# A change to a kernel

A Trainium2 kernel in Tile. Each change is traced through the code before it is run; then its result is given, and at the end why.

## The inputs

From the reference program:

~~~python
kernel_name = 'mk_rec_standalone_d1_rec_5d73a8'
def setup_inputs(seed: int = 0):
    np.random.seed(seed)
    _w = jnp.asarray
    def _rec_inputs():
        import jax
        import jax.numpy as jnp
        _rk = jax.random.key(seed)
        r_feat = -0.000292821 + 1.00034 * jax.random.normal(jax.random.fold_in(_rk, 1), (16384, 256), jnp.float32)
        r_bids = jax.random.randint(jax.random.fold_in(_rk, 2), (16384,), 0, 8, jnp.int32)
        return r_feat, r_bids
    r_feat, r_bids = _rec_inputs()
    def _L0_rec_setup():
        import jax, jax.numpy as jnp
        import numpy as np
        B = 8
        LMAX = 3072
        IN_DIM = 256
        RED = 8
        EPS = 1e-05
        NEG = -1000000000.0
        key = jax.random.key(seed)
        ks = jax.random.split(key, 8)
        N = 16384
        d = IN_DIM
        dqk = d // RED
        feat = jax.random.normal(ks[0], (N, d), jnp.float32)
        bids = jnp.sort(jax.random.randint(ks[1], (N,), 0, B)).astype(jnp.int32)
        s = 1.0 / np.sqrt(d)
        Wq = jax.random.normal(ks[2], (d, dqk), jnp.float32) * s
        Wk = jax.random.normal(ks[3], (d, dqk), jnp.float32) * s
        Wv = jax.random.normal(ks[4], (d, d), jnp.float32) * s
        Wt = jax.random.normal(ks[5], (d, d), jnp.float32) * s
        gamma = jnp.ones((d,), jnp.float32)
        beta = jnp.zeros((d,), jnp.float32)
        return {'feat': feat, 'bids': bids, 'Wq': Wq, 'Wk': Wk, 'Wv': Wv, 'Wt': Wt, 'gamma': gamma, 'beta': beta}
    _L0_rec_all = _L0_rec_setup()
    _L0_rec_in = {k: v for k, v in _L0_rec_all.items() if k in ('Wq', 'Wk', 'Wv', 'Wt', 'gamma', 'beta', )}
    del _L0_rec_all
    return {
        "r_feat": r_feat,
        "r_bids": r_bids,
        "L0_rec_Wq": _L0_rec_in["Wq"],
        "L0_rec_Wk": _L0_rec_in["Wk"],
        "L0_rec_Wv": _L0_rec_in["Wv"],
        "L0_rec_Wt": _L0_rec_in["Wt"],
        "L0_rec_gamma": _L0_rec_in["gamma"],
        "L0_rec_beta": _L0_rec_in["beta"],
    }
~~~

## The kernel

This version passes the check below. Parts that the changes do not touch are left out, as marked.

~~~python
from contextlib import ExitStack
import concourse.bass as bass
import concourse.tile as tile
from concourse import mybir
from concourse.bass import ds, ts
from concourse.masks import make_identity
from concourse._compat import with_exitstack
F32 = mybir.dt.float32
I32 = mybir.dt.int32
BF16 = mybir.dt.bfloat16
F16 = mybir.dt.float16
F8 = mybir.dt.float8e4
# ... lines 13 to 17 left out
P = 128
NB = 8
# ... lines 20 to 23 left out
CT = CH // P
CAP = (LMAX // CH + 1) * CH
FT = 6
FW = FT * P
LT = 3
# ... lines 29 to 43 left out
):
    nc = tc.nc
    N, D = feat.shape
    DQ = wq.shape[1]
    J = N // P
    DH = D // P
    assert J == P and N == P * J and DH == 2 and DQ == 32
    const = ctx.enter_context(tc.tile_pool(name="const", bufs=1))
    dram = ctx.enter_context(tc.tile_pool(name="dram", bufs=1, space=DRAM))
    FB = 19
    TR = -(-(N + NB + CH) // (P * FB)) * P * FB
    t_rows = dram.tile([TR, D], F32, name="t_rows")
    x_rows = dram.tile([TR, D], F32, name="x_rows")
    ident = const.tile([P, P], F32, name="ident")
    make_identity(nc, ident)
    ones = const.tile([P, P], F32, name="ones")
# ... lines 60 to 64 left out
    eps_t = const.tile([P, 1], F32, name="eps_t")
    nc.vector.memset(eps_t, EPS)
    ridx = const.tile([P, J], I32, name="ridx")
    with ExitStack() as att:
        keep = att.enter_context(tc.tile_pool(name="keep", bufs=1))
        n_bc = keep.tile([P, NB], F32, name="n_bc")
# ... lines 71 to 75 left out
        with ExitStack() as prep:
            pp = prep.enter_context(tc.tile_pool(name="prep", bufs=1))
            pps = prep.enter_context(tc.tile_pool(name="prep_ps", bufs=1, space=PSUM))
# ... lines 79 to 104 left out
            irow = pp.tile([P, P], F32, name="irow")
            iota_f(irow, [[1, P]], 0, 0, [P, P], "irow_i")
            pcol = pp.tile([P, 1], F32, name="pcol")
# ... lines 108 to 116 left out
            for m in range(DH):
                ps = pps.tile([P, D], F32, tag="w", name=f"ps_wvT{m}")
# ... lines 119 to 121 left out
            for h in range(DH):
                ps = pps.tile([P, D], F32, tag="w", name=f"ps_wvt{h}")
# ... lines 124 to 156 left out
            sel = pp.tile([NB, P], F32, name="sel")
# ... lines 158 to 190 left out
            def tmp(name):
                return pp.tile([P, J], F32, name=name)
            pos = tmp("pos")
            of_segment(pos, st_bc)
            nc.vector.tensor_sub(pos, tok, pos)
            below, above, neg, same = tmp("below"), tmp("above"), tmp("neg"), tmp("same")
# ... lines 197 to 215 left out
            cbeg = pp.tile([P, NB], F32, name="cbeg")
# ... lines 217 to 227 left out
            gbase = pp.tile([P, NB], F32, name="gbase")
# ... lines 229 to 254 left out
            for side, (a, c) in enumerate(((0, -LMAX), (LMAX - 1, -1))):
                at, at2 = tmp(f"at{side}"), tmp(f"at2{side}")
# ... lines 257 to 268 left out
            zrow = pp.tile([P, NB], F32, name="zrow")
# ... lines 270 to 284 left out
        seg = att.enter_context(tc.tile_pool(name="seg", bufs=1))
# ... lines 286 to 291 left out
        acc = seg.tile([P, CT, D], F32, name="acc")
        den = seg.tile([P, CT], F32, name="den")
        nmax = seg.tile([P, CT], F32, name="nmax")
        for b in range(NB):
# ... lines 296 to 349 left out
            with tc.tile_pool(name=f"psB{b}", bufs=2, space=PSUM) as psB:
                with tc.For_i(0, n_chunks) as qc:
# ... lines 352 to 355 left out
                    with tc.For_i(0, n_chunks) as kc:
                        for t in range(CT):
                            one = slice(t, t + 1)
# ... lines 359 to 379 left out
                            po = psB.tile([P, D], F32, tag="po", name=f"po{b}")
# ... lines 381 to 401 left out
    GT = 8
    fin = ctx.enter_context(tc.tile_pool(name="fin", bufs=1))
    io = ctx.enter_context(tc.tile_pool(name="io", bufs=3))
# ... lines 405 to 434 left out
    for g in range(J // GT):
        nc.vector.tensor_tensor(tt[g], tt[g], over_tokens(stat["mean"]), ALU.subtract)
        sq = io.tile([P, GT, D], F32, tag="y", name=f"sq{g}")
# ... lines 438 to 442 left out
    nc.vector.tensor_mul(stat["scale"], stat["scale"], gamma_bc)
# ... lines 444 to 449 left out
        nc.vector.tensor_tensor(y, tt[g], over_tokens(stat["scale"]), ALU.mult)
# ... lines 451 to 453 left out
ENGINES = ("PE", "ACT", "DVE", "POOL", "SP")
RINGS = {"POOL": 48, "SP": 40, "ACT": 16}
class Op:
    __slots__ = (
        "n", "eng", "emit", "dma", "when", "seq", "waits", "needed", "bit", "val",
        "know", "slot", "loose", "carrier", "quiet",
    )
class Program:
    def __init__(self, nc):
# ... lines 463 to 473 left out
        self.loose, self.done = nc.alloc_semaphore("of_rows"), nc.alloc_semaphore("groups_done")
# ... lines 475 to 477 left out
    def box(self, ap):
        name = ap.tensor.name
        pat = [tuple(x) for x in ap.ap]
        if name not in self.where:
            lo = ap.offset
            hi = lo + sum((n - 1) * s for s, n in pat) + 1
# ... lines 484 to 501 left out
    def op(self, eng, emit, reads=(), writes=(), dma=False, after=(), loose=False, quiet=False):
        o = Op()
        o.n = len(self.ops)
        o.eng, o.emit, o.dma, o.when = eng, emit, dma, self.when
# ... lines 506 to 538 left out
    def settle(self, o, deps):
        eng = o.eng
# ... lines 541 to 569 left out
        clock, mask = base
        clock = dict(clock)
        waits = []
        for d in sorted(dma_want, key=lambda x: -x.n):
            if not mask >> d.bit & 1:
                waits.append(d)
                mask |= 1 << d.bit
                clock, mask = self.merge((clock, mask), d.know)
        for e, (s, d) in sorted(want.items(), key=lambda x: -x[1][1].n):
            if clock.get(e, 0) < s:
                waits.append(d)
                clock[e] = s
                clock, mask = self.merge((clock, mask), d.know)
# ... lines 583 to 597 left out
    def register(self, eng, e, ap, hi, lo=0):
        def emit(x):
            self.regs[(eng, e)] = x.value_load(ap, min_val=lo, max_val=hi)
        self.op(eng, emit, [ap], [], quiet=True)
# ... lines 602 to 604 left out
        self.op(eng, emit, quiet=True)
    def values_of_waits(self):
# ... lines 607 to 627 left out
        done, at = set(), {e: 0 for e in ENGINES}
        moved = True
        while moved:
            moved = False
            for e, ops in order.items():
                while at[e] < len(ops) and all(d.carrier in done for d in ops[at[e]].waits):
# ... lines 634 to 636 left out
        for e, ops in order.items():
            assert at[e] == len(ops), (e, at[e], len(ops), [(d.eng, d.n) for d in ops[at[e]].waits])
        return order
    def run(self):
        nc = self.nc
        order = self.values_of_waits()
        sems = {e: nc.alloc_semaphore(f"at_{e}") for e in ENGINES}
# ... lines 644 to 648 left out
        held = [loose, *sems.values(), *(s for ring in rings.values() for s in ring)]
# ... lines 650 to 662 left out
        def stream(eng):
            ops = order[eng]
            def go(e):
                k = 0
                while k < len(ops):
# ... lines 668 to 672 left out
                    end = k
# ... lines 674 to 684 left out
            block.tensor(stream("PE"))
# ... lines 686 to 689 left out
        self.pg, self.when = pg, when
    def __enter__(self):
        self.old, self.pg.when = self.pg.when, self.when
    def __exit__(self, *_):
        self.pg.when = self.old
class Fast(Program):
    def given(self, e, k):
        return _Given(self, (e, k))
    def mm(self, out, lhsT, rhs, start=True, stop=True):
        return self.op(
            "PE", lambda e: e.matmul(out, lhsT, rhs, start=start, stop=stop, skip_group_check=True),
            [lhsT, rhs], [out],
        )
    def tr(self, out, in_, ident):
        return self.op("PE", lambda e: e.transpose(out, in_, ident), [in_, ident], [out])
    def act(self, out, in_, func, bias=0.0, scale=1.0):
        more = [x for x in (bias, scale) if not isinstance(x, (int, float))]
        return self.op(
            "ACT", lambda e: e.activation(out, in_, func, bias=bias, scale=scale), [in_, *more], [out]
        )
    def copy(self, eng, out, in_):
        if eng == "ACT":
            return self.op("ACT", lambda e: e.copy(out, in_), [in_], [out])
        return self.op(eng, lambda e: e.tensor_copy(out, in_), [in_], [out])
    def tt(self, out, a, b, op, eng="DVE"):
        return self.op(eng, lambda e: e.tensor_tensor(out, a, b, op), [a, b], [out])
    def ts(self, out, a, s1, op0, s2=None, op1=ALU.bypass, accum=None, eng="DVE"):
        more = [x for x in (s1, s2) if x is not None and not isinstance(x, (int, float))]
        outs = [out] if accum is None else [out, accum]
        return self.op(
            eng,
            lambda e: e.tensor_scalar(
                out, a, s1, s2, op0, op1, accum_out=accum, **({"saturate": False} if out.dtype == F8 else {})
            )
            if accum is not None
            else e.tensor_scalar(out, a, s1, s2, op0, op1),
            [a, *more], outs,
        )
# ... lines 728 to 737 left out
    def red(self, out, in_, op=ALU.add):
        return self.op("DVE", lambda e: e.tensor_reduce(out, in_, AX.X, op), [in_], [out])
    def scan(self, out, a, b):
        return self.op(
            "DVE", lambda e: e.tensor_tensor_scan(out, a, b, 0.0, ALU.mult, ALU.add), [a, b], [out]
# ... lines 743 to 747 left out
    def set(self, eng, out, value):
        return self.op(eng, lambda e: e.memset(out, value), [], [out])
# ... lines 750 to 757 left out
    def dma(self, queue, out, in_, after=()):
        return self.op(queue, lambda e: e.dma_start(out, in_), [in_], [out], dma=True, after=after)
    def gather(self, out, table, ind, n, track=True):
        return self.op(
            "POOL",
            lambda e: e.indirect_dma_start(
                out=out, out_offset=None, in_=table,
                in_offset=bass.IndirectOffsetOnAxis(ap=ind, axis=0), bounds_check=n - 1, oob_is_err=False,
            ),
            [ind, table] if track else [ind], [out], dma=True,
        )
    def put(self, table, ind, src, n):
        return self.op(
            "POOL",
            lambda e: e.indirect_dma_start(
                out=table, out_offset=bass.IndirectOffsetOnAxis(ap=ind, axis=0), in_=src,
                in_offset=None, bounds_check=n - 1, oob_is_err=False,
            ),
            [ind, src], [], dma=True, loose=True,
        )
def fast_path(nc, feat, bids, wq, wk, wv, wt, gamma, beta, out, bad):
    N, D = feat.shape
    DQ = wq.shape[1]
    J = N // P
    DH = D // P
    assert J == P and N == P * J and DH == 2 and DQ == 32
    GT = 8
# ... lines 785 to 796 stand in the diff
        h = nc.alloc_sbuf_tensor_at(name, shape, dtype, offset=off)
        pg.place(h, "SB", off, mybir.dt.size(dtype))
        return h
    def new(name, shape, dtype=F32):
        nonlocal end
        size = mybir.dt.size(dtype)
        for d in shape[1:]:
            size *= d
        plan.append((name, shape, dtype, end))
# ... lines 806 to 820 stand in the diff
    q[1], k[1] = new("q1", [P, FT * P]), new("k1", [P, 2, P])
    pa[1] = new("pa1", [P, FT, QA])
    at_values = end
# ... lines 824 to 827 left out
    at_before = end
    q[0], k[0] = new("q0", [P, FT * P]), new("k0", [P, 2, P])
    pa[0] = new("pa0", [P, FT, QA])
    at_lists = end
# ... lines 832 to 845 stand in the diff
    ecat = new("ecat", [P, 2, D])
    xl, tl = new("xl", [P, LT, D]), new("tl", [P, LT, D])
    eb = [new("eb0", [P, GT * P], BF16), new("eb1", [P, GT * P], BF16)]
    sel = at("sel", [P, FT, P], F32, addr(eb[0]))
    sel6 = at("sel6", [P, 2, P], F32, addr(eb[0]) + FT * P * 4)
# ... lines 851 to 893 stand in the diff
        for d in shape[1:]:
            size *= d
        h = at(name, shape, dtype, tmp_at)
        tmp_at += size + -size % 32
        assert tmp_at <= tmp_end
        return h
    wv_sb, wt_sb, wvT = tmp("wv_sb", [P, DH, D]), tmp("wt_sb", [P, DH, D]), tmp("wvT", [P, DH, D])
    zt = tmp("zt", [P, D])
    b_i, bs_i = (tmp(x, [P, J], I32) for x in ("b_i", "bs_i"))
    tri, onesb, sm, sa, sc_ = (
        tmp("tri", [P, P], BF16), tmp("onesb", [P, P], BF16), tmp("sm", [P, P]), tmp("sa", [P, P]),
# ... lines 905 to 908 left out
    nwi, wfl = tmp("nwi", [P, 2], I32), tmp("wfl", [P, 2])
    less, hit1, hit2, popc, stv, lowp = (
        tmp(x, [P, NB]) for x in ("less", "hit1", "hit2", "popc", "stv", "lowp")
    )
    graw = tmp("graw", [P, 2, 32])
    o3 = tmp("o3", [P, NB, J], BF16)
    m3, w3 = tmp("m3", [P, NB, J], BF16), tmp("w3", [P, NB, J])
    own_b = tmp("own_b", [P, J], BF16)
    b_f, tok, same, own = (tmp(x, [P, J]) for x in ("b_f", "tok", "same", "own"))
    lose, row = (tmp(x, [P, J]) for x in ("lose", "row"))
    pci = tmp("pci", [P, 1], I32)
# ... lines 920 to 930 stand in the diff
        pg.place(h, f"PS{i}", 0, 4)
        bank.append(h)
    ps_s, ps_o, ps_m = bank[0:4], bank[4:6], bank[6:8]
# ... lines 934 to 938 left out
    t_rows = nc.dram_tensor("t_rows", [NB * FW, D], F32, kind="Internal").ap()
    row_of = nc.dram_tensor("row_of", [N, 1], I32, kind="Internal").ap()
    edge_of = nc.dram_tensor("edge_of", [N], BF16, kind="Internal").ap()
# ... lines 942 to 973 left out
    pg.copy("DVE", wfl[:, 0:1], nwi[:, 0:1])
    pg.tt(wfl[:, 1:2], pcol[:], wfl[:, 0:1], ALU.subtract)
    pg.tt(wfl[:, 0:1], pcol[:], wfl[:, 0:1], ALU.add)
    for eng in ENGINES:
        pg.leave(eng)
    def blank(h):
        for b in bank[h]:
            pg.copy(
# ... lines 982 to 988 stand in the diff
    pg.set("POOL", reads_r[:], 0.0)
    pg.set("POOL", eps_t[:], EPS)
    pg.set("POOL", ones_n[:], 1.0 / N)
    pg.set("POOL", rdens[:], 1.0)
    pg.set("POOL", graw[:], 0.0)
    pg.set("POOL", acc[:], 0.0)
    for i in range(2):
        pg.set("POOL", vs[i][:, :, D : D + 1], 1.0)
# ... lines 997 to 1002 left out
    def prefix(lo, hi, ps=None):
        n = hi - lo
        ps = ps or nb()
# ... lines 1006 to 1013 left out
        def last_():
            up = min(hi, NB)
            pg.ts(armf[:, lo:up], n_bc[0:1, lo:up], 4.0 * P, ALU.is_ge)
            pg.stt(tiles_i[:, lo:up], n_bc[0:1, lo:up], 5.0 * P, armf[:, lo:up], ALU.is_ge, ALU.add)
        return first, then, last_
    def spread(e, ps=None, eng="ACT"):
# ... lines 1020 to 1022 left out
        pg.copy(eng, dl[:, e % 2, 0:J], b)
    def list_tests(e, T, part=None):
        if part != 1:
            pg.ts(ge[:, e % 2, 0 : T * P], it16[:, 0 : T * P], cbeg[:, e : e + 1], ALU.is_ge)
        if part == 0:
            return
        if e < NB:
            at_ = e * FT
            pg.ts(mask[:, at_ : at_ + T], rcol[:, 0:T], n_1[:, e : e + 1], ALU.is_ge, NEG, ALU.mult)
            pg.ts(reads_r[:, at_ : at_ + T], rcol[:, 0:T], n_bc[:, e : e + 1], ALU.is_lt)
# ... lines 1033 to 1056 stand in the diff
    def into_xT(h, lo, hi, src):
        pg.act(xT[:, h, lo:hi], src, AF.Identity, bias=negx[:, h : h + 1])
# ... lines 1059 to 1065 stand in the diff
        for t in range(4, 6):
# ... lines 1067 to 1073 stand in the diff
    def project(e, c):
        b = nb()
        lo, n = c * QA, (QA if c == 0 else QB)
        for t in (None,) if c == 0 else (4, 5):
            at0, w = (0, QA) if t is None else ((t - 4) * P, P)
            with present(e, t or 0):
                for h in range(DH):
                    pg.mm(
                        b[:, at0 : at0 + w], w4[:, h, :], xT[:, h, lo + at0 : lo + at0 + w],
                        start=(h == 0), stop=(h == DH - 1),
                    )
        qe, ke = q[e % 2], k[e % 2]
        with present(e, 4 * c):
            pg.act(qe[0:96, lo : lo + n], b[0:96, 0:n], AF.Identity, bias=cqk[0:96, :])
            pg.act(qe[96:P, lo : lo + n], b[0:32, 0:n], AF.Identity, bias=cqk[0:32, :])
            for t in range(n // P):
                g = 32 * t
                pg.copy("DVE", ke[g : g + 32, c, :], b[96:P, t * P : (t + 1) * P])
    def values(e, c, only=None):
        b = nb()
        for i in range(2):
            t = 2 * c + i
            with present(e, t):
                for h in range(DH):
                    pg.mm(
                        b[:, i * D : (i + 1) * D], xT[:, h, t * P : (t + 1) * P], wvt[:, h, :],
                        start=(h == 0), stop=(h == DH - 1),
                    )
        with present(e, 2 * c):
            pg.copy("ACT", vs[e % 2][:, 2 * c : 2 * c + 2, 0:D], b[:].rearrange("p (t d) -> p t d", t=2))
    def scores(e, c, tiles):
        qe, ke = q[e % 2], k[e % 2]
        def bank_of(t, lo, w):
            at0 = lo + (QB if t >= 4 and c == 1 else 0)
            return ps_s[t % 4][:, at0 : at0 + w]
        def product(t, lo, w):
            g = slice(32 * (t % 4), 32 * (t % 4) + 32)
            pg.mm(bank_of(t, lo, w), ke[g, t // 4, :], qe[g, c * QA + lo : c * QA + lo + w])
        if c == 0:
            for t in tiles:
                with present(e, t):
                    product(t, 0, QA)
            for t in tiles:
                with present(e, t):
                    m = e * FT + t
                    pg.act(pa[e % 2][:, t, :], bank_of(t, 0, QA), AF.Exp, bias=mask[:, m : m + 1])
            return
        with pg.given(e, 0):
            for t in range(5):
                product(t, 0, P)
        with pg.given(e, 1):
            for t in range(5):
                product(t, P, P)
            product(5, 0, QB)
        for k_, parts in ((0, [(t, 0, P) for t in range(5)]), (1, [(t, P, P) for t in range(5)] + [(5, 0, QB)])):
            with pg.given(e, k_):
                for t, lo, w in parts:
                    m = e * FT + t
                    pg.act(pb[:, t, lo : lo + w], bank_of(t, lo, w), AF.Exp, bias=mask[:, m : m + 1])
# ... lines 1133 to 1139 stand in the diff
                    start=(t == 0), stop=(t == 3),
# ... lines 1141 to 1154 stand in the diff
            pg.copy("ACT", spot[:], ones[:, 0:1])
        if u in (3, 5):
            lo, n = (0, 4) if u == 3 else (4, 2)
# ... lines 1158 to 1178 stand in the diff
    pg.scan(lm[:, 0, 0:J], ones[:], own0[:])
    first, then, last_ = prefix(0, 1)
    spread(0)
    for g in (1, 2):
        pg.copy("ACT", w4[:, :, g * DQ : (g + 1) * DQ], w4[:, :, 0:DQ])
    zero_rows(1)
# ... lines 1185 to 1191 stand in the diff
    h0()
    h1 = list_half(0, 1, ps_s[3])
    pg.tt(sm[:], sm[:], sc_[:], ALU.subtract)
    pg.tt(sm[:], sm[:], sa[:], ALU.add)
    sA, sB = ps_o
    pg.mm(sA[:, 0:NB], sm[:], less[:])
    pg.mm(sB[:, 256:257], sm[:], ones[:, 0:1])
    then()
    pg.ts(ident[:], irow[:], pcol[:], ALU.is_equal)
    pg.ts(popc[:, 0:1], sB[:, 256:257], 7.0, ALU.add, 0.5, ALU.mult)
    pg.ts(hit1[:], sA[:, 0:NB], popc[:, 0:1], ALU.is_equal)
# ... lines 1203 to 1209 stand in the diff
            pg.tr(b[:, h * P : (h + 1) * P], wv_sb[:, h, m * P : (m + 1) * P], ident[:])
        pg.copy("ACT", wvT[:, m, :], b[:, 0:D])
    def wv_wt(h):
        b = bank[2 + h]
        for m in range(DH):
            pg.mm(b[:, 0:D], wvT[:, m, h * P : (h + 1) * P], wt_sb[:, m, :], start=(m == 0), stop=(m == 1))
        pg.copy("ACT", wvt[:, h, :], b[:, 0:D])
    pg.mm(sA[:, 0:NB], sm[:], less[:])
# ... lines 1218 to 1232 left out
    def owners(e):
# ... lines 1234 to 1239 left out
        pg.scan(lm[:, e, 0:J], ones[:], own1[:])
    bx = [bank[0], bank[1]]
    def turned(t):
        for h in range(DH):
            pg.tr(bx[h][:, t * P : (t + 1) * P], xs[:, t, h * P : (h + 1) * P], ident[:])
    turned(0)
    for h in range(DH):
        pg.red(xsum[:, h : h + 1], bx[h][:, 0:P])
    pg.ts(negx[:], xsum[:], rc[:], ALU.mult, -1.0, ALU.mult)
    wv_wt(0)
# ... lines 1250 to 1256 stand in the diff
    first, then, last_ = prefix(1, 2)
    spread(1, ps_s[3])
    pg.ts(cqk[:], sA[:, 0:1], -1.0, ALU.mult)
    first()
    list_tests(1, FT, 0)
    for h in range(DH):
        into_xT(h, 0, QB, bx[h][:, 0:QB])
    h0, h1 = list_half(1, 0, ps_s[2]), list_half(1, 1, ps_s[3])
    turned(3)
    then()
    list_tests(1, FT, 1)
# ... lines 1268 to 1295 stand in the diff
    pg.tr32(gb[:].rearrange("p s i -> p (s i)"), graw[:].rearrange("p s i -> p (s i)"))
    work = []
    def slot(n=1):
        for _ in range(n):
            if work:
                work.pop(0)()
    def everyone():
# ... lines 1303 to 1326 left out
        def g2():
            def by_e(x):
                return x.unsqueeze(2).to_broadcast([1, NB, NG])
            def by_g(x):
                return x.unsqueeze(1).to_broadcast([1, NB, NG])
            pg.ts(g16[:], irow[0:1, 0:NG], float(GT * P), ALU.mult)
            pg.tt(gcmp[:], by_e(st_hi[0:1, :]), by_g(g16[:]), ALU.is_gt)
            pg.ts(g16[:], g16[:], float(GT * P), ALU.add)
            pg.tt(gcmp2[:], by_g(g16[:]), by_e(st_lo[0:1, :]), ALU.is_gt)
            pg.tt(gcmp[:], gcmp[:], gcmp2[:], ALU.mult)
            pg.tt(gcmp[:], gcmp[:], by_g(turn_of[:]), ALU.mult)
            pg.red(grp[:], gcmp[:], ALU.max)
            pg.ts(upto[:], grp[:], 1.0, ALU.max)
# ... lines 1340 to 1350 stand in the diff
        def a():
            pg.ts(frow[:], ecol[:], float(FW), ALU.mult)
            pg.stt(gbase[:], frow[:], 1.0, cbeg[:, 0:NB], ALU.subtract, ALU.add)
            pg.tt(w3[:], lm[:, 0:NB, 0:J], over_j(gbase[:]), ALU.add)
# ... lines 1355 to 1384 left out
        def g():
# ... lines 1386 to 1389 left out
            ps = nb()
# ... lines 1391 to 1403 left out
        def counts():
# ... lines 1405 to 1410 left out
            ps = nb()
            pg.mm(ps[:, 0:4], we[:], s7[:].rearrange("p s i -> p (s i)"))
            pg.ts(cnt7[:].rearrange("p s i -> p (s i)"), ps[:, 0:4], float(N), ALU.mult)
            for i in (1, 0):
                e, lo = NB - 1 - i, 4 * i
# ... lines 1416 to 1463 left out
    def one_hot():
        C = NG // 2
        def part(c):
# ... lines 1467 to 1475 left out
            def end():
# ... lines 1477 to 1482 left out
        ps = [part(c) for c in range(C)]
# ... lines 1484 to 1491 left out
    def group_in(i, after=()):
        pg.dma("SP", fb[i % NF][:], feat3[ORDER[i]], after)
# ... lines 1494 to 1497 left out
    lag, ready = [], []
    steps = {0: (1, 2, 3, 4, 5), 1: (0, 1, 3), 2: (1, 2, 3, 5)}
    def third_list():
        first, then, last_ = prefix(3, 4)
# ... lines 1502 to 1508 left out
    for e in range(NB - 1):
        n = e + 1
        for eng in ("PE", "ACT", "DVE"):
# ... lines 1512 to 1519 left out
        for u in range(FT):
            if 0 < e and ahead < NB and u == 0:
                first = list_half(ahead, 0, ps_s[2])
            if e == 4 and u == 2:
# ... lines 1524 to 1530 stand in the diff
                xt_main(n, 0)
                xt_main(n, 1)
                first()
                list_tests(2, FT, 0)
                then()
                list_tests(2, FT, 1)
                last_()
# ... lines 1538 to 1549 left out
            if e == 5 and 1 <= u < 1 + LT:
# ... lines 1551 to 1554 left out
            if u == 4 and e + 3 < NB and e:
                list_tests(e + 3, FT)
            if u == 4:
# ... lines 1558 to 1578 stand in the diff
            if u == 4:
                scores(n, 0, range(4, 6))
            if u == 5:
                values(n, 2)
# ... lines 1583 to 1609 stand in the diff
    for x in lag:
        square(*x)
# ... lines 1612 to 1621 stand in the diff
            scores(e, 1, None)
        attended(e, u)
        for x in ready:
            moments(*x)
        ready = [(e, u)]
        if u == 1:
            for t in range(3, FT):
# ... lines 1629 to 1638 stand in the diff
        attended(e, u)
    pg.act(ecat[:, 1, :], ecat[:, 0, :], AF.Square)
    for u in (0, 1, 2):
        choose_rows(u)
    pg.mm(sums[:], ones_n[:], acc[:].rearrange("p s d -> p (s d)"), start=True, stop=False)
    for u in (4, 5):
        choose_rows(u)
        choose_ahead(u)
# ... lines 1647 to 1653 stand in the diff
    pg.mm(b_e[:, 0:D], ident[:], ecat[:, 0, :], start=False, stop=True)
    def unit(i, x):
        return fb[i % NF][:, x : x + 2, :].rearrange("p t d -> p (t d)")
# ... lines 1657 to 1663 stand in the diff
    pg.tr32(st_t[:], sums[:])
    mq = st_t[:].rearrange("p (s c i) -> p s c i", s=2, i=32)[:, :, :, 0:1].rearrange("p s c i -> p s (c i)")
    pg.tt(v8[:], mq[:, 0, :], mq[:, 0, :], ALU.mult)
    pg.tt(v8[:], mq[:, 1, :], v8[:], ALU.subtract)
    pg.ts(v8[:], v8[:], 0.0, ALU.max)
    pg.act(s8[:], v8[:], AF.Sqrt, bias=eps_t[:])
    pg.recip(s8[:], s8[:])
    pg.tt(ss8[:, 0, :], s8[:], gt_, ALU.mult)
    pg.tt(v8[:], mq[:, 0, :], ss8[:, 0, :], ALU.mult)
    pg.tt(ss8[:, 1, :], bt_, v8[:], ALU.subtract)
# ... lines 1674 to 1677 left out
    scale, shift = ss[:, 0:D], ss[:, D : 2 * D]
# ... lines 1679 to 1683 left out
    for r in range(2):
        h = slice(64 * r, 64 * r + 64)
        pg.tt(y3[h, r, :], ye[h, :], yh[h, :], ALU.subtract)
    def normal(parts):
        def over_t(a, T):
            return a.unsqueeze(1).to_broadcast([P, T, D])
        for step in range(3):
            for when, y, x, T in parts:
                with when():
                    if step < 2:
                        pg.tt(y, y, over_t((scale, shift)[step], T), (ALU.mult, ALU.add)[step])
# ... lines 1695 to 1704 stand in the diff
    def finish(w):
        pg.op("SP", lambda e: e.sem_inc(done, 1), [], [], after=[w])
    stores, counted = [], 0
    for c in range(NG // 2):
        pair = (2 * c, 2 * c + 1)
        for x in range(0, GT, 2):
# ... lines 1711 to 1722 left out
            for r, i in enumerate(pair):
                if by_act:
                    pg.copy("ACT", unit(i, x), pf[r][:])
                elif early:
                    pg.copy("DVE", unit(i, x), pf[r][:])
                else:
                    pg.tt(unit(i, x), unit(i, x), pf[r][:], ALU.add)
        for i in pair:
            f = fb[i % NF]
# ... lines 1732 to 1739 stand in the diff
        for e in {1: (0,), 2: (1,), 3: (2,), 4: (3, 4), 5: (5, 6), 6: (7,)}.get(c, ()):
            rows(e)
        if c == 6:
            normal([(ExitStack, tl[:], xl[:], LT)])
        if c == 2:
            pg.ts(good[:], rdens[:], LIM, ALU.is_lt)
            pg.stt(good[:], rdens[:], 1.0 / LIM, good[:], ALU.is_gt, ALU.mult, accum=odd[:])
            pg.ts(odd[:], odd[:], -1.0, ALU.mult, float(TT), ALU.add)
# ... lines 1748 to 1757 stand in the diff
        pg.register(eng, "bad", bad[0:1, 0:1], P * NB * FT + NB + 1)
    for x in stores[counted:]:
        finish(x)
    pg.op("POOL", lambda x: (x.wait_ge(done, 1), x.wait_ge(done, pg.regs[("POOL", "lastg")])), [], [])
    for t in range(LT):
        with ExitStack() if t < LT - 1 else pg.given("third", 0):
            pg.put(out, idx[:, TT + t : TT + t + 1], tl[:, t, :], N)
    held = pg.run()
    held.append(pg.done)
    room.close()
# ... lines 1768 to 1770 left out
    nc.gpsimd.wait_ge(pg.loose, pg.regs[("POOL", "writes")])
# ... lines 1772 to 1777 left out
def whole(nc, feat, bids, wq, wk, wv, wt, gamma, beta, out):
    with nc.sbuf_tensor("bad", [P, 1], I32) as bad:
        regs, marks = fast_path(nc, feat, bids, wq, wk, wv, wt, gamma, beta, out, bad)
        engines = {"PE": nc.tensor, "ACT": nc.scalar, "DVE": nc.vector, "POOL": nc.gpsimd, "SP": nc.sync}
        for name, eng in engines.items():
# ... lines 1783 to 1800 left out
def kernel(**inputs):
# ... lines 1802 to 1806 left out
    for name in _INS:
        a = np.ascontiguousarray(inputs[name])
        arrays[f"in_{name}"] = a
        args.append(
            nc.dram_tensor(f"in_{name}", a.shape, mybir.dt.from_np(a.dtype), kind="ExternalInput").ap()
        )
    for i, (shape, dtype) in enumerate(_OUTS):
        dt = mybir.dt.from_np(np.dtype(dtype))
        args.append(nc.dram_tensor(f"out_{i}", shape, dt, kind="ExternalOutput").ap())
# ... lines 1816 to 1818 left out
~~~

## The check

Each version is built for the chip and then run in the instruction-level simulator with its race detector on. The run must end, and the outputs must be finite and agree with the reference within bounds. A version can fail by a data race, a semaphore race, a deadlock, NaN or inf, wrong values, a read of memory that it has not written, or a refusal by the build. The simulator fills memory that was never written with NaN and refuses most reads of bytes that still belong to an earlier tile. Tile gives a tile its slot at its first write; tiles of one tag take their slots in the order in which the code first writes them, while other ready work may be reordered; a deadlock over slots is found when the kernel is built.

## Change 1, to the kernel above

~~~diff
--- before.py
+++ after.py
@@ -785,12 +785,13 @@
     NG = J // GT
     NL = NB + 1
     TT = NB * FT
+    TS = TT - 2
     EDGE = (NB - 2) * FW + 4 * P
     QA, QB = 4 * P, 2 * P
     pg = Fast(nc)
     room = ExitStack()
     start = nc._sbuf_addr_for_side("left")
-    start += -start % 64
+    start += -start % 32
     end = start
     plan = []
     def at(name, shape, dtype, off):
@@ -806,15 +807,25 @@
         h = at(name, shape, dtype, end)
         end += size + -size % 32
         return h
+    def many(name, n, w=1):
+        return cut(new(name, [P, n * w]), *[w] * n)
+    def cut(h, *widths):
+        ends = [sum(widths[: i + 1]) for i in range(len(widths))]
+        return [h[:, x - w : x] for x, w in zip(ends, widths)]
     def addr(h):
         return pg.where[h.name][1]
-    xs = new("xs", [P, TT, D])
+    def slot_of(e, u):
+        return e * FT + u - (2 if e else 0)
+    def tiles_of(e):
+        return FT if e else 4
+    rooms = [new(f"room{i}", [P, GT, D]) for i in range(2)]
+    xs = new("xs", [P, TS, D])
     hot = new("hot", [P, NG // 2, GT, P], F8)
     SQ = 4
-    tk = new("tk", [P, TT + SQ, D])
-    sq = [tk[:, TT + i, :] for i in range(SQ)]
+    tk = new("tk", [P, TS + SQ, D])
+    sq = [tk[:, TS + i, :] for i in range(SQ)]
     pa, vs, q, k = [None] * 2, [None] * 2, [None] * 2, [None] * 2
-    at_end = addr(tk) + TT * D * 4
+    at_end = addr(tk) + TS * D * 4
     pb = new("pb", [P, FT, QB])
     vs[1] = new("vs1", [P, FT, D + 1])
     at_scores = end
@@ -832,14 +843,15 @@
     lm, dl = new("lm", [P, NL, J], BF16), new("dl", [P, 2, J + 2], BF16)
     ge = new("ge", [P, 2, FT * P], BF16)
     it16 = new("it16", [P, FT * P], F16)
-    pos, below, above = new("pos", [P, J]), new("below", [P, J]), new("above", [P, J])
-    free_at = [at_lists]
+    irow, jc, turn_of = new("irow", [P, P]), new("jc", [P, FT]), new("turn_of", [1, NG])
+    crow, cown, cidx = new("crow", [32, 1], I32), new("cown", [32, 1]), new("cidx", [32, 1], I32)
+    cdiag = new("cdiag", [32, 2 * NB])
+    free_at = [addr(x) for x in rooms] + [at_lists]
     for x in (at_before, at_values, at_scores, at_end):
         free_at += [x, x + 8192]
     NF = len(free_at)
     fb = [at(f"f{i}", [P, GT, D], F32, x) for i, x in enumerate(free_at)]
-    assert end >= at_lists + 8192
-    ident, ones, irow = new("ident", [P, P]), new("ones", [P, P]), new("irow", [P, P])
+    ident, ones = new("ident", [P, P]), new("ones", [P, P])
     ones_n = new("ones_n", [P, P])
     acc = new("acc", [P, 2, D])
     by_reads = new("by_reads", [P, 3, P])
@@ -851,43 +863,32 @@
     st_t = at("st_t", [P, 2 * D], F32, addr(eb[0]))
     ss = at("ss", [P, 2 * D], F32, addr(eb[1]))
     ye = at("ye", [P, D], F32, addr(acc) + 1024)
-    yh = at("yh", [P, D], BF16, addr(acc))
-    y3 = new("y3", [P, 2, D], BF16)
-    ehot = new("ehot", [P, 1])
-    pcol, pm, emod = new("pcol", [P, 1]), new("pm", [P, 1]), new("emod", [P, 1])
+    yh = at("yh", [P, D], BF16, addr(by_reads))
+    y3 = at("y3", [P, 2, D], BF16, addr(acc))
+    pcol, pm, emod, ehot, wc, e8, off, first_p = many("cols", 8)
+    cqk, rc, eps_t, spot, spot2, odd, ecf = many("more_cols", 7)
+    cbeg, n_bc, n_1, over, cnt_f = many("by_list", 5, NL)
+    v8, s8, zrow, gbase, frow = many("by_segment", 5, NB)
     ecol, rcol = new("ecol", [P, NB]), new("rcol", [P, FT])
-    cbeg, n_bc = new("cbeg", [P, NL]), new("n_bc", [P, NL])
-    n_1 = new("n_1", [P, NL])
-    later = new("later", [P, 2])
-    rsq, cnt7, e7, ew = new("rsq", [P, D]), new("cnt7", [P, 2, 2]), new("e7", [P, 2]), new("ew", [P, 2, FT])
-    hc, wc, s7 = new("hc", [P, NG // 2]), new("wc", [P, 1]), new("s7", [P, 2, 2])
-    e8, eof, off, first_p = new("e8", [P, 1]), new("eof", [P, 2]), new("off", [P, 1]), new("first_p", [P, 1])
-    crow, cown, cidx = new("crow", [32, 1], I32), new("cown", [32, 1]), new("cidx", [32, 1], I32)
-    cdiag = new("cdiag", [32, 2 * NB])
+    later, e7, eof, xsum, negx = many("pairs", 5, 2)
+    rsq = at("rsq", [P, D], F32, addr(ecat) + 1024)
+    cnt7, ew = new("cnt7", [P, 2, 2]), new("ew", [P, 2, FT])
+    hc, s7 = new("hc", [P, NG // 2]), new("s7", [P, 2, 2])
     mask, idx = new("mask", [P, TT]), new("idx", [P, TT + LT], I32)
     reads_r, rdens = new("reads_r", [P, TT]), new("rdens", [P, TT])
-    jc = new("jc", [P, FT])
-    xsum, negx, cqk, rc = new("xsum", [P, 2]), new("negx", [P, 2]), new("cqk", [P, 1]), new("rc", [P, 1])
     rid_f, one_b = new("rid_f", [P, 2, LT]), new("one_b", [P, 1], BF16)
-    eidx, ridl, idxo = new("eidx", [P, 1], I32), new("ridl", [P, LT], I32), new("idxo", [P, LT], I32)
-    eps_t, spot, spot2 = new("eps_t", [P, 1]), new("spot", [P, 1]), new("spot2", [P, 1])
-    armf, arm = new("armf", [1, NB]), new("arm", [1, 2 * NB], I32)
-    upto = new("upto", [1, NB], I32)
-    tiles_i, writes = new("tiles_i", [1, NB], I32), new("writes", [1, 1], I32)
-    lastg, third_l = new("lastg", [1, 1], I32), new("third_l", [1, 1], I32)
+    eidx, ridl, idxo = cut(new("places", [P, 1 + 2 * LT], I32), 1, LT, LT)
+    armf = new("armf", [1, NB])
+    upto, tiles_i, writes, lastg, third_l = cut(new("numbers", [1, 2 * NB + 3], I32), NB, NB, 1, 1, 1)
     gb = new("gb", [P, 2, 32])
     gt_, bt_ = gb[:, 0, 0:NB], gb[:, 1, 0:NB]
     ss8 = new("ss8", [P, 2, NB])
-    v8, s8 = new("v8", [P, NB]), new("s8", [P, NB])
-    odd, over = new("odd", [P, 1]), new("over", [P, NL])
-    good = new("good", [P, TT])
-    zrow, gbase, frow = new("zrow", [P, NB]), new("gbase", [P, NB]), new("frow", [P, NB])
+    good = at("good", [P, TT], F32, addr(mask))
     edge = new("edge", [P, 2, NB])
-    pick, ecf = new("pick", [P, 2 * NB]), new("ecf", [P, 1])
+    pick = new("pick", [P, 2 * NB])
     we = new("we", [P, P])
-    cnt_f, turn_of = new("cnt_f", [P, NL]), new("turn_of", [1, NG])
-    tmp_at = addr(tk) + (3 * FT - 2) * D * 4
-    tmp_end = addr(tk) + TT * D * 4
+    tmp_at = addr(tk) + (3 * FT - 4) * D * 4
+    tmp_end = addr(tk) + TS * D * 4
     def tmp(name, shape, dtype=F32):
         nonlocal tmp_at
         size = mybir.dt.size(dtype)
@@ -920,11 +921,13 @@
     st_bc, st_lo, st_hi = (tmp(x, [P, NB]) for x in ("st_bc", "st_lo", "st_hi"))
     at1, at2 = tmp("at1", [P, J]), tmp("at2", [P, J])
     at_h = tmp("at_h", [P, J], BF16)
+    pos, below, above = tmp("pos", [P, J]), tmp("below", [P, J]), tmp("above", [P, J])
     row_i = tmp("row_i", [P, J], I32)
     g16, gcmp = tmp("g16", [1, NG]), tmp("gcmp", [1, NB, NG])
     gcmp2 = at("gcmp2", [1, NB, NG], F32, addr(row))
     grp, parts_i = tmp("grp", [1, NB]), tmp("parts_i", [P, 1], I32)
-    room.enter_context(nc.sbuf_tensor("arena", [P, (end - start + 127) // 4], F32))
+    assert end >= at_lists + 8192
+    room.enter_context(nc.sbuf_tensor("arena", [P, (end - start + 31) // 4], F32))
     bank = []
     for i in range(8):
         h = room.enter_context(nc.psum_tensor(f"ps{i}", [P, 512], F32))
@@ -982,7 +985,10 @@
                 "ACT", b[:].rearrange("p (n c) -> p n c", n=4), ones[:].unsqueeze(1).to_broadcast([P, 4, P])
             )
     def zero_rows(e):
-        pg.copy("ACT", xs[:, e * FT : (e + 1) * FT, :], zt[:].unsqueeze(1).to_broadcast([P, FT, D]))
+        n = tiles_of(e)
+        pg.copy(
+            "ACT", xs[:, slot_of(e, 0) : slot_of(e, 0) + n, :], zt[:].unsqueeze(1).to_broadcast([P, n, D])
+        )
     zero_rows(0)
     blank(slice(4, 6))
     pg.dma("SP", bs_i[0 : P - PS, :], bids2[PS:P, :])
@@ -1033,24 +1039,27 @@
     came = {}
     def list_half(e, h, ps):
         at_ = e * FT
-        pc = ps[:, 0 : 3 * (J + 1)].rearrange("p (t x) -> p t x", t=3)
-        for t in range(3):
+        n = 1 if e == 0 and h else 3
+        pc = ps[:, 0 : n * (J + 1)].rearrange("p (t x) -> p t x", t=n)
+        for t in range(n):
             c = 3 * h + t
             pg.mm(pc[:, t, :], ge[:, e % 2, c * P : (c + 1) * P], dl[:, e % 2, 0 : J + 1])
         def finish():
-            for t in range(3):
+            for t in range(n):
                 c = 3 * h + t
                 pg.ts(
                     junk[t % 2][:], pc[:, t, 0:J], rcol[:, c : c + 1], ALU.is_le, None, ALU.add,
                     accum=jc[:, c : c + 1],
                 )
             pg.tt(
-                idx[:, at_ + 3 * h : at_ + 3 * h + 3], pc[:, :, J : J + 1].rearrange("p t x -> p (t x)"),
-                jc[:, 3 * h : 3 * h + 3], ALU.add,
+                idx[:, at_ + 3 * h : at_ + 3 * h + n], pc[:, :, J : J + 1].rearrange("p t x -> p (t x)"),
+                jc[:, 3 * h : 3 * h + n], ALU.add,
             )
-            for t in range(3 * h, 3 * h + 3):
+            for t in range(3 * h, 3 * h + n):
                 if e < NB:
-                    came[e] = pg.gather(xs[:, at_ + t, :], feat, idx[:, at_ + t : at_ + t + 1], N, track=False)
+                    came[e] = pg.gather(
+                        xs[:, slot_of(e, t), :], feat, idx[:, at_ + t : at_ + t + 1], N, track=False
+                    )
         return finish
     def present(e, t):
         return ExitStack() if t < 4 else pg.given(e, t - 4)
@@ -1059,7 +1068,7 @@
     def xt_main(e, h):
         b = nb()
         for t in range(4):
-            pg.tr(b[:, t * P : (t + 1) * P], xs[:, e * FT + t, h * P : (h + 1) * P], ident[:])
+            pg.tr(b[:, t * P : (t + 1) * P], xs[:, slot_of(e, t), h * P : (h + 1) * P], ident[:])
         into_xT(h, 0, QA, b[:])
     def xt_rest(e):
         b = nb()
@@ -1067,7 +1076,7 @@
             with present(e, t):
                 for h in range(DH):
                     lo = h * QB + (t - 4) * P
-                    pg.tr(b[:, lo : lo + P], xs[:, e * FT + t, h * P : (h + 1) * P], ident[:])
+                    pg.tr(b[:, lo : lo + P], xs[:, slot_of(e, t), h * P : (h + 1) * P], ident[:])
         with present(e, 4):
             for h in range(DH):
                 into_xT(h, QA, QA + QB, b[:, h * QB : (h + 1) * QB])
@@ -1133,7 +1142,7 @@
     def attend(e, u):
         po = ps_o[u % 2]
         src, w = (pa[e % 2], u) if u < 4 else (pb, u - 4)
-        for t in (0, 1, 2, 4, 5, 3):
+        for t in (0, 1, 2, 4, 5, 3) if e else range(4):
             with present(e, max(t, u)):
                 pg.mm(
                     po[:, 0 : D + 1], src[:, t, w * P : (w + 1) * P], vs[e % 2][:, t, :],
@@ -1141,14 +1150,14 @@
                 )
     def attended(e, u):
         po = ps_o[u % 2]
-        m = e * FT + u
+        m, at_ = e * FT + u, slot_of(e, u)
         last = e == NB - 1
         with present(e, u if last else 0):
             pg.recip(rdens[:, m : m + 1], po[:, D : D + 1])
         if last and u >= 4:
             pg.set("DVE", spot2[:], 0.0)
         with present(e, u if last else 0):
-            pg.act(tk[:, m, :], po[:, 0:D], AF.Identity, scale=rdens[:, m : m + 1])
+            pg.act(tk[:, at_, :], po[:, 0:D], AF.Identity, scale=rdens[:, m : m + 1])
             if last:
                 pg.act(sq[m % SQ], po[:, 0:D], AF.Square, scale=rdens[:, m : m + 1])
         if last and u >= 4:
@@ -1158,21 +1167,21 @@
             r = e * FW + lo * P
             pg.dma(
                 "ACT" if (e, u) == (NB - 2, 5) else "SP", t_rows[r : r + n * P, :].rearrange("(t p) d -> p t d", p=P),
-                tk[:, e * FT + lo : e * FT + lo + n, :],
+                tk[:, slot_of(e, lo) : slot_of(e, lo) + n, :],
             )
     def mark(po):
         pg.mm(po[:, 510:511], ident[:], ones[:, 0:1])
     def square(e, u):
         m = e * FT + u
-        pg.act(sq[m % SQ], tk[:, m, :], AF.Square)
+        pg.act(sq[m % SQ], tk[:, slot_of(e, u), :], AF.Square)
     def moments(e, u):
-        m = e * FT + u
+        m, at_ = e * FT + u, slot_of(e, u)
         one = reads_r[:, m : m + 1]
-        two = bass.AP(tk, m * D, [[(TT + SQ) * D, P], [(TT + m % SQ - m) * D, 2], [1, D]])
+        two = bass.AP(tk, at_ * D, [[(TS + SQ) * D, P], [(TS + m % SQ - at_) * D, 2], [1, D]])
         pg.op(
             "DVE",
             lambda e: e.scalar_tensor_tensor(acc[:], two, one, acc[:], ALU.mult, ALU.add),
-            [tk[:, m, :], sq[m % SQ], one, acc[:]], [acc[:]],
+            [tk[:, at_, :], sq[m % SQ], one, acc[:]], [acc[:]],
         )
     cast_bids()
     pg.ts(own0[:], b_f[:], 0.0, ALU.is_equal, pm[:], ALU.mult)
@@ -1185,7 +1194,7 @@
     pg.ts(less[:], ecol[:], b_f[:, 0:1], ALU.is_gt)
     pg.ts(sa[:], irow[:], pcol[:], ALU.is_ge)
     first()
-    list_tests(0, FT, 0)
+    list_tests(0, 4, 0)
     h0 = list_half(0, 0, ps_s[2])
     pg.stt(sm[:], irow[:], wfl[:, 0:1], sa[:], ALU.is_lt, ALU.mult)
     pg.ts(sc_[:], irow[:], wfl[:, 1:2], ALU.is_ge)
@@ -1203,7 +1212,7 @@
     pg.mm(sB[:, 0:NB], b_f[:], hit1[:])
     h1()
     pg.tt(less[:], sB[:, 0:NB], ecol[:], ALU.is_lt)
-    list_tests(0, FT, 1)
+    list_tests(0, 4, 1)
     def wv_turned(m):
         b = bank[m]
         for h in range(DH):
@@ -1250,7 +1259,6 @@
     turned(1)
     for h in range(DH):
         pg.mm(sA[:, 0:1], w4[:, h, :], negx[:, h : h + 1], start=(h == 0), stop=(h == 1))
-    last_()
     owners(1)
     turned(2)
     wv_wt(1)
@@ -1268,28 +1276,28 @@
     for h in range(DH):
         into_xT(h, QB, QA, bx[h][:, QB:QA])
     h0()
-    for eng in ("PE", "ACT", "DVE"):
-        pg.register(eng, 0, tiles_i[0:1, 0:1], 2)
     project(0, 0)
-    xt_rest(0)
     h1()
     last_()
     for e in range(2, NB):
-        pg.dma("SP", xs[:, e * FT : (e + 1) * FT, :], zt[:].unsqueeze(1).to_broadcast([P, FT, D]), [came[1]])
+        pg.dma(
+            "SP", xs[:, slot_of(e, 0) : slot_of(e, 0) + FT, :], zt[:].unsqueeze(1).to_broadcast([P, FT, D]),
+            [came[1]],
+        )
+    pg.dma(
+        "SP", t_rows[4 * P : FW, :].rearrange("(t p) d -> p t d", p=P),
+        zt[:].unsqueeze(1).to_broadcast([P, FT - 4, D]),
+    )
     for x in (xl, tl, ecat):
         n = x.shape[1]
         pg.dma("SP", x[:], zt[:].unsqueeze(1).to_broadcast([P, n, D]))
     pg.set("POOL", ridl[:], NB * FW)
-    pg.set("POOL", y3[:], 0.0)
     pg.set("POOL", crow[:], 30000)
     for i, g in enumerate(ORDER):
         pg.set("POOL", turn_of[:, g : g + 1], float(i + 1))
     values(0, 0)
     scores(0, 0, range(4))
-    project(0, 1)
     values(0, 1)
-    scores(0, 0, range(4, 6))
-    values(0, 2)
     mark(ps_o[0])
     pg.copy("ACT", spot[:], ones[:, 0:1])
     owners(2)
@@ -1340,11 +1348,12 @@
             pg.red(lastg[:], grp[:], ALU.max)
             pg.ts(lastg[:], lastg[:], 1, ALU.max)
             pg.ts(third_l[:], n_bc[0:1, NB:NL], float((LT - 1) * P), ALU.is_gt)
-            pg.copy("DVE", armf[:], tiles_i[:])
-            pg.red(grp[:, 0:1], armf[:])
+            pg.copy("DVE", armf[:, 1:NB], tiles_i[:, 1:NB])
+            pg.red(grp[:, 0:1], armf[:, 1:NB])
             pg.tt(grp[:, 0:1], grp[:, 0:1], third_l[:], ALU.add)
             pg.ts(writes[:], grp[:, 0:1], float(4 * NB + LT - 1), ALU.add, 16.0, ALU.mult)
-            pg.ts(over[:, 0:NB], n_bc[:, 0:NB], float(FW), ALU.is_ge)
+            pg.ts(over[:, 0:1], n_bc[:, 0:1], 4.0 * P, ALU.is_ge)
+            pg.ts(over[:, 1:NB], n_bc[:, 1:NB], float(FW), ALU.is_ge)
             pg.ts(over[:, NB:NL], n_bc[:, NB:NL], float(LW), ALU.is_ge)
         return [a, b, c, d, f, g, g2]
     def tables():
@@ -1524,7 +1533,8 @@
                 lost = list_half(NB, 0, nb())
             if e == 5 and 2 <= u < 2 + LT:
                 doubled(u - 2)
-            attend(e, u)
+            if u < tiles_of(e):
+                attend(e, u)
             if e == 0 and u == 0:
                 first, then, last_ = prefix(2, 3, ps_s[2])
                 spread(2, ps_s[3])
@@ -1558,21 +1568,23 @@
                 values(n, 0)
             if u == 5:
                 values(n, 1)
-            attended(e, u)
+            if u < tiles_of(e):
+                attended(e, u)
             if u == 0:
                 if ahead < NB:
                     second()
                 if e == NB - 2:
                     for t in range(LT):
                         pg.gather(tl[:, t, :], t_rows[0 : (NB - 2) * FW, :], ridl[:, t : t + 1], (NB - 2) * FW)
-                    group_in(0)
+                    group_in(2)
                 if e:
                     xt_main(n, 0)
                     xt_main(n, 1)
             if u == 1:
                 xt_rest(n)
                 project(n, 0)
-                scores(e, 1, None)
+                if e:
+                    scores(e, 1, None)
             if u == 3:
                 project(n, 1)
                 scores(n, 0, range(4))
@@ -1583,27 +1595,31 @@
             for x in ready:
                 moments(*x)
             ready = []
-            lag.append((e, u))
+            if u < tiles_of(e):
+                lag.append((e, u))
             for _ in range(0 if e == 0 else 2 if u % 2 else 1):
                 if lag:
                     square(*lag[0])
                     ready.append(lag.pop(0))
             if e == 0 and u in (1, 5):
                 pg.copy("ACT", spot[:], ones[:, 0:1])
+            if e == NB - 3 and u in (1, 2):
+                group_in(u - 1)
             if e == NB - 2 and u == 4:
                 pg.gather(ecat[:, 0, :], t_rows[0:EDGE, :], eidx[:], EDGE)
-                group_in(1)
-                group_in(2)
+                group_in(3)
+                group_in(4)
             if e == NB - 2 and u >= 3:
                 repeated(u - 3)
             if e == 4 and u == 3:
-                pg.set("POOL", tk[:, TT - 2 : TT, :], 0.0)
+                pg.set("POOL", tk[:, TS - 2 : TS, :], 0.0)
                 pg.register("POOL", "writes", writes[:], 16 * (6 * NB + LT), 16 * (4 * NB + LT - 1))
                 pg.register("POOL", "lastg", lastg[:], NG, 1)
                 pg.register("POOL", "third", third_l[:], 1)
                 for e_ in range(NB):
                     pg.register("POOL", ("g", e_), upto[0:1, e_ : e_ + 1], NG, 1)
-                    pg.register("POOL", e_, tiles_i[0:1, e_ : e_ + 1], 2)
+                    if e_:
+                        pg.register("POOL", e_, tiles_i[0:1, e_ : e_ + 1], 2)
     slot(99)
     e = NB - 1
     b_e, sums = ps_m
@@ -1612,10 +1628,10 @@
         ready.append(x)
     def choose_rows(u):
         with present(e, u):
-            pg.mm(b_e[:, 0:D], sel[:, u, :], tk[:, e * FT + u, :], start=(u == 0), stop=False)
+            pg.mm(b_e[:, 0:D], sel[:, u, :], tk[:, slot_of(e, u), :], start=(u == 0), stop=False)
     def choose_ahead(u):
         with present(e - 1, u):
-            pg.mm(b_e[:, 0:D], sel6[:, u - 4, :], tk[:, (e - 1) * FT + u, :], start=False, stop=False)
+            pg.mm(b_e[:, 0:D], sel6[:, u - 4, :], tk[:, slot_of(e - 1, u), :], start=False, stop=False)
     for u in range(4):
         attend(e, u)
         if u == 2:
@@ -1629,10 +1645,10 @@
                 m = e * FT + t
                 pg.ts(by_reads[:, t - 3, :], ones_n[:], reads_r[:, m : m + 1], ALU.mult)
         if u == 0:
-            group_in(3)
-            group_in(4)
-    group_in(5)
-    group_in(6)
+            group_in(5)
+            group_in(6)
+    group_in(7)
+    group_in(8)
     for u in (4, 5):
         attend(e, u)
         mark(ps_s[3])
@@ -1647,7 +1663,7 @@
     for u in (4, 5, 3):
         m = e * FT + u
         with present(e, u):
-            pg.mm(sums[:, 0:D], by_reads[:, u - 3, :], tk[:, m, :], start=False, stop=False)
+            pg.mm(sums[:, 0:D], by_reads[:, u - 3, :], tk[:, slot_of(e, u), :], start=False, stop=False)
             pg.mm(sums[:, D : 2 * D], by_reads[:, u - 3, :], sq[m % SQ], start=False, stop=False)
     choose_rows(3)
     pg.mm(sums[:], we[:], ecat[:].rearrange("p s d -> p (s d)"), start=False, stop=True)
@@ -1657,7 +1673,8 @@
     for x in (0, 2, 4):
         for r in range(2):
             pg.mm(bank[x + r][:], ident[:], unit(r, x), start=True, stop=False)
-    for i in range(7, NF):
+    pg.set("POOL", y3[:], 0.0)
+    for i in range(9, NF):
         group_in(i)
     for t in range(LT):
         pg.gather(tl[:, t, :], t_rows, ridl[:, t : t + 1], NB * FW)
@@ -1695,10 +1712,10 @@
                     else:
                         pg.stt(y, y, 0.0, x, ALU.max, ALU.add)
     def rows(e):
-        m = e * FT
+        m = slot_of(e, 0)
         parts = [
             ((lambda lo=lo: present(e, lo)), tk[:, m + lo : m + hi, :], xs[:, m + lo : m + hi, :], hi - lo)
-            for lo, hi in ((4, 5), (5, 6), (0, 4))
+            for lo, hi in (((4, 5), (5, 6), (0, 4)) if e else ((0, 4),))
         ]
         normal(parts)
     done = pg.done
@@ -1732,8 +1749,8 @@
             stores.append(
                 pg.op("SP", lambda e, i=i, f=f: e.dma_start(out3[ORDER[i]], f[:]), [f[:]], [], dma=True)
             )
-            if i >= 3 and i - 3 + NF < NG:
-                group_in(i - 3 + NF)
+            if i >= 4 and i - 4 + NF < NG:
+                group_in(i - 4 + NF)
             while counted < i - 1 or counted < min(i, 3):
                 finish(stores[counted])
                 counted += 1
@@ -1748,10 +1765,10 @@
             pg.red(cnt_f[:, 0:1], over[:])
     for e in range(NB):
         pg.op("POOL", lambda x, e=e: (x.wait_ge(done, 1), x.wait_ge(done, pg.regs[("POOL", ("g", e))])), [], [])
-        for t in range(FT):
+        for t in range(tiles_of(e)):
             m = e * FT + t
             with present(e, t):
-                pg.put(out, idx[:, m : m + 1], tk[:, m, :], N)
+                pg.put(out, idx[:, m : m + 1], tk[:, slot_of(e, t), :], N)
     pg.mm(bank[0][:, 0:1], ones[:], odd[:])
     pg.tt(bad[:], bank[0][:, 0:1], cnt_f[:, 0:1], ALU.add)
     for eng in ENGINES:
~~~

### Trace

1. The diff in order.
 - `TS = TT - 2` = 46; start alignment 64 to 32.
 - Helpers `many`, `cut`, `slot_of`, `tiles_of`; two new `rooms` of 8192 bytes; `xs` and `tk` shortened by two tiles.
 - `irow, jc, turn_of, crow, cown, cidx, cdiag` move into the list region; `pos, below, above` move to temporaries in `tk`.
 - `free_at` gains the rooms, so NF goes 9 to 11.
 - `yh` moves onto `by_reads`, `y3` onto `acc`, `rsq` onto `ecat`'s second half, `good` onto `mask`. Small columns are packed; `arm` disappears.
 - The arena's slack shrinks.
 - List 0 has four tiles: list building, projections, scores, attention, store, registers and puts change. A zero DMA fills `t_rows[4*P:FW]`.
 - `tiles_i` column 0 is no longer written or summed; `over` for list 0 tests 512.
 - Group loads are renumbered; `y3` is zeroed late; the refill test becomes `i >= 4`.

2. Indices. `slot_of(0,3)`=3, `slot_of(1,0)`=4, `slot_of(2,4)`=14, `slot_of(7,5)`=45, the last of 46. `tk` holds 50 tiles and `sq` sits at 46 to 49. The hand-built AP in `moments` has row length `(TS + SQ) * D` and step `(TS + m % SQ - at_) * D`. For (1,0), m=6 and at_=4: the step is 46+2-4=44 tiles, landing on tile 48 = `sq[2]`. For (6,5), m=41 and at_=39: 46+1-39=8, tile 47 = `sq[1]`. Both match the writer `sq[m % SQ]`.

3. Does skipping two entries of list 0 let one square overwrite another before its moment? List 1's first four trips square (0,0); (0,1),(0,2); (0,3); (1,0),(1,1). Each trip emits `moments` of the previous trip first, and the pair (1,0),(1,1) uses sq 2 and 3. No pair collides.

4. List 0 producers and consumers. `list_tests(0, 4, ...)` fills `ge` columns 0 to 511. `list_half(0,1)` has n=1 and reads c=3, columns 384 to 511. `jc` and `idx` 0 to 3 are written, and four gathers go to `xs` 0 to 3. `project(0,0)` covers xT 0 to 511. Values come in two pairs, so `vs[0]` tiles 0 to 3 are written. `attend` with e=0 runs `range(4)`, start at 0 and stop at 3, so `pb` and `vs` tiles 4 and 5 are never read. `attended` stops at u=3, and its store writes four tiles. `rows(0)` takes (0,4) only and the puts run four tiles. `reads_r` and `rdens` columns 4 and 5 hold their POOL memsets, so `good` over 48 columns reads written bytes.

5. The `tiles_i` registers for list 0 are gone from PE, ACT, DVE and POOL. Does any `given(0, ...)` remain? `scores(e, 1, None)` is under `if e`. `project(0,1)`, `xt_rest(0)` and `values(0,2)` are removed, and the attention calls are under `u < tiles_of(e)`. `choose_ahead` uses e-1=6. None is printed.

6. `tiles_i[0]` and `armf[0]` are unwritten because the first `last_()` is removed. The remaining readers skip column 0: `armf[:, 1:NB]` and its reduction, POOL registers under `if e_`, the registers of PE, ACT and DVE for `n = e + 1`, and `last_` itself. `writes` counts 32 fixed puts, tiles of lists 1 to 7, two of the last list and `third_l`. The puts give 4+7*4=32, the same conditionals, and LT-1=2 plus the third. The counts agree. If list 0 reaches 512 rows, `over` becomes 1 and feeds `bad`.

7. `t_rows[4*P:FW]` was stored by (0,5). Now two tiles of zeros go there from `zt`, a tracked DMA, before the gathers that name `t_rows` as a tracked read. `zt` lies in `tk` from tile 14 on, and a later write of those tiles meets the read in the same tracking.

8. Temporaries start at tile 3*6-4=14, which is list 2's u=4, as before (16 in the old numbering). The window stays 32768 bytes. The printed temporaries add to about 26 KiB with the 1536 new bytes. Lines 905 to 908 are left out, so the total cannot be closed, but several KiB stand free. The `TS-2:TS` memset at list 4 begins 30 KiB into the window, as before.

9. Overlays. `y3` takes `acc` bytes 0 to 1023 and `ye` 1024 to 2047, so they do not overlap. `yh` takes 512 of `by_reads`' 1536 bytes. The old `yh` at `acc` would have met `y3`; it moved. The POOL memset of `y3` comes after `pg.mm(sums[:], ones_n[:], acc...)` and before the two half writes `y3[h, r, :]`. `at` calls `pg.place` with the byte offset, so the memset is ordered behind the PE read. `good` is written at c=2, after the last exp that reads `mask`. `rsq`'s uses are in omitted lines; the printed `act` rewrites all of `ecat[:, 1, :]` before the `we` product.

10. The list region. `lm` 2304 + `dl` 544 + `ge` 3072 + `it16` 1536 = 7456. `irow` ends at 7968, `jc` 8000, `turn_of` 8064, `crow` to `cidx` 8160, `cdiag` 8224. The assertion of 8192 holds. Buffer 2 covers these and is loaded at list 6, u=0. Is `irow` read later? The printed reads are the early comparisons and `g16`, all before it. `jc` is used with `ge` and `it16`, which die there anyway. Reads inside `repeated` or the `sel` building are left out.

11. Group loads. Old indices 0 to 8 become 2 to 10 at the same trips, so each overlaid region is refilled at the same point as before. Indices 0 and 1 go to rooms nobody else names, at list 5. The refill runs i=4 to 8, loading 11 to 15 into buffers 0 to 4, whose stores were issued at i-4. Sixteen groups are covered, and group 11 is loaded before pair c=5 reads it.

12. SBUF sum: rooms 16384, `xs` 47104, `hot` 8192, `tk` 51200, `pb` 6144, `vs1` 6176, list-1 set 16384, list-0 set 16384, lists 8224, `ident` through `eb` 17408, small tensors near 2.7 KiB: about 196,300. The values region must hold two 8 KiB buffers, at least 16384, so about 212,700, against 208 KiB = 212,992 that the Trainium skill gives as usable (approximately). Lines 824 to 827, which set that region's true size, are left out. The margin is at most a few hundred bytes; the smaller alignment and arena slack fit that closeness, and the printed lines show no excess.

13. Packed columns are slices of a placed tensor, used only by further slicing. `addr` is called on whole tensors only (for example `mask`, `by_reads`, `acc`, `ecat`, `rooms`). Row width 2*NB+3=19 matches its cuts and 1+2*LT=7 matches its own. The POOL memsets touch SBUF only, which the PSUM page permits.

14. Weighing: no printed line breaks order, indices or counts. The riskiest new access is the late `y3` memset over `acc`, closed by the tracked placement and its position after the `sums` product. What remains is the space margin and omitted readers of `irow` and `rsq`. The forecast is a pass, with a build refusal over space the likeliest alternative.

Verdict before the run: it passes the check (chance of passing: 70 in 100).

### Result

The version passed the check.

## Why change 1 passed

A near version read memory that it had not written, or went out of bounds:

~~~text
RuntimeError: Attempt to read data for sbuf tensor ident_83 (id: 41) accessed memory that's potentially conflicting with
  - f2_74 (line 798, 
~~~

From that version to this one (the hunks that bear on the fault; 5 others are left out):

~~~diff
--- before.py
+++ after.py
@@ -842,4 +844,7 @@
     ge = new("ge", [P, 2, FT * P], BF16)
     it16 = new("it16", [P, FT * P], F16)
+    irow, jc, turn_of = new("irow", [P, P]), new("jc", [P, FT]), new("turn_of", [1, NG])
+    crow, cown, cidx = new("crow", [32, 1], I32), new("cown", [32, 1]), new("cidx", [32, 1], I32)
+    cdiag = new("cdiag", [32, 2 * NB])
     free_at = [addr(x) for x in rooms] + [at_lists]
     for x in (at_before, at_values, at_scores, at_end):
@@ -847,5 +852,5 @@
     NF = len(free_at)
     fb = [at(f"f{i}", [P, GT, D], F32, x) for i, x in enumerate(free_at)]
-    ident, ones, irow = new("ident", [P, P]), new("ones", [P, P]), new("irow", [P, P])
+    ident, ones = new("ident", [P, P]), new("ones", [P, P])
     ones_n = new("ones_n", [P, P])
     acc = new("acc", [P, 2, D])
~~~

The place that could most easily have broken is the list region. `free_at` puts buffer `f2` at `at_lists`, and the buffer is 8192 bytes per partition. After this change `pos`, `below` and `above` no longer pad that region. `lm` 2304, `dl` 544, `ge` 3072 and `it16` 1536 add to 7456.

The passing version fills the rest with `irow` 512, `jc` 32, `turn_of` 64, `crow`, `cown` and `cidx` 96, and `cdiag` 64. That makes 8224, so `ident` starts 32 bytes beyond `f2`.

In the near version `new("ident", [P, P])` follows `it16` directly. `ident` then spans 7456 to 7968, wholly inside `f2`, and `ones` loses its first 224 bytes. `ident` is still needed after `group_in(2)`, for example in `mark`. The message names exactly `ident` and `f2`; which read raised it is not printed.

The line `assert end >= at_lists + 8192` did not protect this. It now stands after every allocation and tests the final `end`. In the earlier kernel it stood before `ident`, and the three 512-byte tensors brought the region to 8992.

The rule comes from the code's addresses and the message: only data dead before the load may lie under `f2`.

The trace in hindsight. The forecast was right. Step 10 decided it: its sum, 7456 to 8224, recounts correctly and places `ident` beyond the 8192 bytes of `f2`. Step 10 does not say that the assertion it cites now tests the final `end`; its own sum is what closes the risk. Step 14 named the `y3` memset as riskiest, while the near version broke in step 10's region.

Steps 8, 9, 10 and 12 rested on left-out lines: temporaries, uses of `rsq`, late readers of `irow`, and the size of the values region. The pass settles these for the simulated run and the build; a chip was not run.

To carry over. When tensors are removed from a region that a fixed-size buffer later overlays, add up what remains and see which tensor now begins inside the buffer's length. Check also that any size assertion still stands before the next long-lived allocation.
